# A change to a kernel

A Trainium2 kernel in raw Bass. Each change is traced through the code before it is run; then its result is given, and at the end why.

## The inputs

From the reference program:

~~~python
kernel_name = 'mk_flamingo_gated_d1_seqx_r2_9a6f6f'
~~~

The reference program's inputs, by name, type and shape:

~~~text
x: float32 [4, 1024, 1024]
ctx_1024: float32 [4, 1024, 512]
g_xattn: float32 [1]
g_ffn: float32 [1]
L0_xattn_in_proj_w: float32 [1024, 512]
L0_xattn_conv_w: float32 [1024, 1, 4]
L0_xattn_conv_b: float32 [1024]
L0_xattn_x_proj_w: float32 [64, 1024]
L0_xattn_dt_proj_w: float32 [1024, 32]
L0_xattn_dt_proj_b: float32 [1024]
L0_xattn_A_log: float32 [1024, 16]
L0_xattn_D: float32 [1024]
L0_ffn_router_w: float32 [1024, 16]
L0_ffn_router_b: float32 [16]
L0_ffn_expert_w: float32 [1024, 1024]
L0_ffn_expert_b: float32 [1024]
~~~

## The kernel

This version passes the check below. Parts that the changes do not touch are left out, as marked.

~~~python
from contextlib import ExitStack
import numpy as np
import concourse.bass as bass
from concourse import mybir
ALU = mybir.AluOpType
ACT = mybir.ActivationFunctionType
AX = mybir.AxisListType
F32 = mybir.dt.float32
U32 = mybir.dt.uint32
BF16 = mybir.dt.bfloat16
P = 128
B, L, D = 4, 1024, 1024
DM = 512
KC = DM // P
E = D // P
NS = 16
R = 32
TAPS = 4
HB = 2
T = L // HB
TT = T // P
NC = B * HB
NX = 16
TOPK = B * L // NX
EPS = 1e-5
GN = 2
GQ = NS // GN
G = E * GQ
QN = 2
QG = NS // QN
NQ = 4
QW = NS // NQ
NG = E * QG
NU = E * NS
NST = 8
NDB = 3
BITS = 30
HALO = TAPS - 1
# ... lines 39 to 47 left out
POOL_GROUPS = [g for g in range(NG) if g % QG in (1, 4, 7)]
DVE_GROUPS = [g for g in range(NG) if g not in POOL_GROUPS]
# ... lines 50 to 59 left out
LN2_SLOT = [82 + 16 * t for t in range(TT)]
SQ_SLOT = [s + 1 for s in LN2_SLOT]
RS_SLOT = [s + 2 for s in LN2_SLOT]
XF_SLOT = [s + 5 for s in LN2_SLOT]
# ... lines 64 to 66 left out
LGA_SLOT = [s + 2 for s in LG_SLOT]
SMI_SLOT, EXP_SLOT, SMO_SLOT, ST_SLOT = [LG_SLOT[-1] + 4], [LG_SLOT[-1] + 6], [LG_SLOT[-1] + 8], [LG_SLOT[-1] + 10]
# ... lines 69 to 77 stand in the diff
    tasks = [(j, k) for j, k in at([s + late_by for s in IN_SLOT], g, h) if k > 1]
    if h == 0:
        tasks += [(j, 1) for j, s in enumerate(IN_FIRST) if s + late_by == g - G]
    return tasks
def n(h, K, k):
    return min(h * K + k, NC * K)
def wait(eng, sem, value):
    if value > 0:
        eng.wait_ge(sem, value)
def n_made(groups, h, g):
    return n(h, len(groups), sum(k <= g for k in groups))
def bank_of(h, k):
    return (h * NU + k) % NDB
def mamba_moe(nc, x, ctxT, g_xattn, g_ffn, winT, conv_w, conv_b, xpT, dtpT, dt_b, a_log, dvec,
              router_w, router_b, expert_w, expert_b, consts, row_masks, out):
    with ExitStack() as ctx:
        def sb(name, shape, dt=F32):
            return ctx.enter_context(nc.sbuf_tensor(name, shape, dt))
        def bank(name):
            return ctx.enter_context(nc.psum_tensor(name, [P, 512], F32))
        def sem(name):
            return ctx.enter_context(nc.semaphore(name))
# ... lines 100 to 106 stand in the diff
        cb = sb("cb", [P, E])
        dtb = sb("dtb", [P, E])
        an = sb("an", [P, E * NS])
        dv = sb("dv", [P, E])
        rw = sb("rw", [P, E, NX])
        rb = sb("rb", [1, NX])
        one = sb("one", [1, P])
# ... lines 114 to 116 left out
        ident = con[:]
# ... lines 118 to 121 left out
        ctx_sb = sb("ctx_sb", [P, KC, T])
        xt = sb("xt", [P, TT, D // 2])
        sz = sb("sz", [P, E // 2, T])
        halo = sb("halo", [P, E, HALO])
        halw = [sb(f"halw{i}", [P, E, HALO - i]) for i in range(HALO)]
# ... lines 127 to 133 stand in the diff
        carry = sb("carry", [P, E, NS])
        xr = [sb(f"xr{i}", [P, D]) for i in range(2)]
        xfT = sb("xfT", [P, NPIECE, E // 2, P])
        wk = sb("wk", [P, NRING, T])
        stg = sb("stg", [P, T])
# ... lines 139 to 147 left out
        rs2 = sb("rs2", [P, TT])
# ... lines 149 to 152 left out
        lg = sb("lg", [P, TT, NX])
# ... lines 154 to 157 left out
        small = sb("small", [P, 16])
        bits = sb("bits", [P, 4], U32)
        bbc = sb("bbc", [P, NS, T])
        cbc = sb("cbc", [P, NS, T])
        pairs += [sb(f"states{i}", [P, 2 * QN, T]) for i in range(2, NST // 2)]
        states = [t[:, QN * i:QN * (i + 1), :] for t in pairs for i in range(2)]
        pDec = [bank(f"pDec{i}") for i in range(NDB)]
        pU = bank("pU")
        pY = bank("pY")
        pA = bank("pA")
        pD = bank("pD")
        pM = bank("pM")
# ... lines 170 to 182 left out
        s_x2w = sem("x2_written")
# ... lines 184 to 187 left out
        s_ns = sem("states_summed")
        s_szp = sem("gate_turned")
        s_szs = sem("turned_gate_on_chip")
        s_xfp = sem("xf_transposed")
        s_lgm = sem("logits_done")
        s_lga = sem("logits_on_chip")
        s_xin = sem("xin_ready")
        s_u = sem("u_ready")
        s_low = sem("xproj_on_chip")
        s_sp = sem("step_size_ready")
# ... lines 198 to 203 stand in the diff
        s_hw = sem("halo_products")
        s_hal = sem("halo_added")
        s_bmd = sem("input_ready_dve")
        s_bmp = sem("input_ready_pool")
        s_scan = sem("scan_done")
# ... lines 209 to 211 left out
        s_skip = sem("skip_added")
# ... lines 213 to 218 left out
        s_bn = sem("ln2_steps")
        s_rs2 = sem("ln2_rstd")
        s_sq = sem("ln2_squares")
        s_pr = sem("ln2_pow")
        s_sm = sem("softmax_steps")
        s_sto = sem("scores_ready")
        s_dt = sem("dt_ready")
        s_dcp = sem("dtu_in_psum")
        s_hc = sem("states_times_c")
# ... lines 228 to 233 stand in the diff
        s_mask = sem("masks_in")
        s_big = sem("expert_bias_in")
        s_wk = [sem(f"expert_ring{i}_in") for i in range(NRING)]
        s_wres = sem("expert_weights_in")
        s_moe = sem("product_steps")
        s_pe = sem("product_on_chip")
        s_pw = sem("product_written")
        s_ld = [sem(f"tile{i}_back") for i in range(NSLOT)]
# ... lines 242 to 247 stand in the diff
        def spread(t2):
            return t2[:].rearrange("p (a t) -> p a t", a=1).broadcast_to([P, QN, T])
        def tiles_of(t):
            return [t[:, 2 * i:2 * i + 2, :].rearrange("p s t -> p (s t)") for i in range(t.shape[1] // 2)]
        stage = [x for t in (bbc, *pairs, cbc, sz) for x in tiles_of(t)]
        stage += tiles_of(xt) + [xr[0][:], xr[1][:]] + tiles_of(wk)
# ... lines 254 to 256 left out
        def eT(e):
            return slice(e * P, (e + 1) * P)
        ebias = steps[:].rearrange("p a t -> p (a t)")
        masks = pairs[1][:, 3, :][:, 0:2 * P + NC]
        same_expert = masks[:, 0:P]
        earlier = masks[:, P:2 * P]
# ... lines 263 to 271 stand in the diff
        def _(sp):
            def w(dst, src):
                sp.dma_start(dst, src).then_inc(s_w, 16)
# ... lines 275 to 277 left out
            def load_win(h, j):
                wait(sp, s_in, n(h, E, j - 1))
                sp.dma_start(win[j % 2][:], winT[j]).then_inc(s_win[j % 2], 16)
            def store_x2(h, part):
                if h < NC - 1:
                    wait(sp, s_x2, n(h, E, (part + 1) * (E // 2)))
                    sp.dma_start(x2_dram[h, :, :, part * 512:(part + 1) * 512], xt[:]).then_inc(s_x2w, 16)
# ... lines 285 to 298 left out
            def load_x(h, part):
# ... lines 300 to 303 left out
                else:
                    wait(sp, s_x2w, n(h, 32, 16 * part))
                sp.dma_start(x_last[part if h == NC - 1 else 0][:], x[h].rearrange("(t p) d -> p t d", p=P)[
                    :, :, part * 512:(part + 1) * 512]).then_inc(s_x, 16)
            def load_xr(h, t):
                if h == NC - 1:
                    return
                if t == 0:
                    wait(sp, s_x2w, n(h, 32, 32))
                else:
# ... lines 314 to 320 stand in the diff
                    wait(sp, s_moe, c - NRING + 1)
                    sp.dma_start(wk[:, c % NRING, :], expert_w[k * P:(k + 1) * P, hh * 512:(hh + 1) * 512]) \
                        .then_inc(s_wk[c % NRING], 16)
            def store_unit(h, i):
                if h < NC - 1:
                    wait(sp, s_pe, n(h, 2 * TT, i + 1))
                    sp.dma_start(prod_dram[h, :, i // 2, i % 2 * 512:(i % 2 + 1) * 512], stg[:]).then_inc(s_pw, 16)
# ... lines 328 to 331 left out
            def broadcast(dst, h, row):
# ... lines 333 to 335 left out
            def load_b(h, q):
                wait(sp, s_scan, n(h - 1, NU, NS * (E - 1) + QW * q + QN + 1))
# ... lines 338 to 354 left out
            def side(h, g):
# ... lines 356 to 376 left out
                for i, k in at(UW_SLOT, g, h):
                    store_unit(k, i)
                for i, k in at(STB_SLOT, g, h):
                    store_bc(k)
                for i, k in at(LB_SLOT, g, h):
# ... lines 382 to 389 stand in the diff
            w(con[:], consts)
            for dst, src in ((cw, conv_w), (cb, conv_b), (dtb, dt_b), (dv, dvec), (xp, xpT), (al, a_log),
                             (rw, router_w)):
                w(dst if dst is al else dst[:], src)
            w(rb[:], router_b.rearrange("(a s) -> a s", a=1))
# ... lines 395 to 414 left out
            for h in range(NC):
                half(h)
            sp.wait_ge(s_bmd, n(NC, len(DVE_GROUPS), 0))
# ... lines 418 to 425 stand in the diff
                sp.dma_start(pr[i], prod_dram[h, :, t, :]).then_inc(s_ld[i], 16)
                sp.dma_start(x2b[i], x2_dram[h, :, t, :]).then_inc(s_ld[i], 16)
            sp.wait_ge(s_hc, n(NC, NP, 0))
            sp.wait_ge(s_ns, n(NC, NG, 0))
            sp.wait_ge(s_szp, n(NC, E, 0))
# ... lines 431 to 449 stand in the diff
                wait(pe, s_szs, gates)
# ... lines 451 to 456 left out
                for part in range(KC):
                    mm = pe.matmul(pA[:], win[j % 2][:, part, :], ctx_sb[:, part, :],
                                   start=(part == 0), stop=(part == KC - 1))
                mm.then_inc(s_in, 1)
            def xproj(h, part, gates):
                wait(pe, s_szs, gates)
                if part % 2 == 0:
                    wait(pe, s_u, n(h - 1, 2, part // 2 + 1))
                for e in range(part * 2, part * 2 + 2):
                    mm = pe.matmul(pA[0:2 * R, :], xp[:, e, :], u[h % 2][:, e, :], start=(e == 0), stop=(e == E - 1))
# ... lines 467 to 473 left out
            def sum_states(h, g):
                e, q = divmod(g, QG)
                wait(pe, s_hc, n(h, NP, g // 2 + 1))
                if q == 0:
                    wait(pe, s_x2, n(h, E, e))
                    wait(pe, s_diag, n(h, E, e + 1))
                    for t in range(TT):
                        mm = pe.matmul(pY[:, eT(t)], u[h % 2][:, e, eT(t)], ddiag[:], start=(t == 0), stop=False)
                    mm.then_inc(s_skip, 1)
                for i in range(QN):
                    for t in range(TT):
                        mm = pe.matmul(pY[:, eT(t)], states[g % NST][:, i, eT(t)], ident, start=False,
                                       stop=(q == QG - 1 and i == QN - 1 and t == TT - 1), is_transpose=True)
                mm.then_inc(s_ns, 1)
            def turn_gate(h, e, taps, lows):
# ... lines 489 to 491 left out
                wait(pe, s_szs, n(h, E, e))
                for t in range(TT):
                    mm = pe.transpose(pA[:, eT(t)], sz[:, e % (E // 2), eT(t)], ident)
# ... lines 495 to 510 stand in the diff
                return xfT[:, (h * 2 * TT + f) % NPIECE]
            def logits(h, t, steps_read):
                wait(pe, s_xfT, n(h, 2 * TT, 2 * t + 2))
                wait(pe, s_sp, steps_read)
                pe.matmul(pD[:, 0:NX], one[:], rb[:], start=True, stop=False)
                for f in range(2):
                    piece = piece_of(h, 2 * t + f)
                    for k in range(4):
# ... lines 519 to 540 stand in the diff
                return i, k
            def side(h, g):
# ... lines 543 to 548 left out
                for e, k in at(DTP_SLOT, g, h):
                    f, kf = latest(XFP_SLOT, g)
                    wait(pe, s_xfT, n(h - kf, 2 * TT, f + 1))
# ... lines 552 to 558 left out
            def late(h, g):
                for i, k in at(SUM_SLOT, g, h):
                    sum_states(k, i)
                for e, k in at(SZT_SLOT, g, h):
                    turn_gate(k, e, taps_before(h, g), n(k, 1, 2 if SZT_SLOT[e] > XP_SLOT[0] + G else 1))
# ... lines 564 to 567 left out
                for f, k in at(XFP_SLOT, g, h):
# ... lines 569 to 578 stand in the diff
                pe.wait_ge(s_wf[j], 16)
                for part in range(KC):
                    mm = pe.matmul(pIn[j][:], win_first[j][:, part, :], ctx_sb[:, part, :],
                                   start=(part == 0), stop=(part == KC - 1))
                mm.then_inc(s_in, 1)
            pe.wait_ge(s_w, 16 * NW)
            pe.wait_ge(s_c, 6)
            for e in range(E):
                pe.wait_ge(s_uf, e + 1)
                mm = pe.matmul(pIn[0][0:2 * R, :], xp[:, e, :], u[0][:, e, :], start=(e == 0), stop=(e == E - 1))
# ... lines 589 to 610 stand in the diff
            pe.wait_ge(s_sel, 8)
# ... lines 612 to 617 stand in the diff
                wait(act, s_in, n(h, E, j + 1))
                wait(act, s_skip, n(h - 2, E, j + 1))
                if h % HB == 0:
                    nc.scalar.copy(halo[:, j, :], bank[:, T - HALO:T])
                nc.scalar.activation(u[h % 2][:, j, :], bank[:], ACT.Identity, bias=cb[:, j:j + 1],
                                     scale=cw[:, j, HALO:HALO + 1]).then_inc(s_xin, 1)
# ... lines 624 to 654 left out
            def gate_out(h, e):
# ... lines 656 to 659 left out
                nc.scalar.copy(szT[(e + 1) % 2][:], pA[:]).then_inc(s_szs, 1)
            def row_mean(h, t):
                k = n(h, 3 * TT, 3 * t)
                wait(act, s_xr[t % 2], n(h, 16 * TT // 2, 16 * (t // 2 + 1)))
                nc.scalar.activation(unread[:], xr[t % 2][:], ACT.Copy, accum_out=sums[:, 0, t:t + 1]).then_inc(s_bn, 1)
                act.wait_ge(s_bn, k + 1)
                nc.scalar.activation(nm2[:, t:t + 1], sums[:, 0, t:t + 1], ACT.Copy, scale=-1.0 / D).then_inc(s_bn, 1)
            def row_variance(h, t):
                act.wait_ge(s_bn, n(h, 3 * TT, 3 * t) + 2)
                nc.scalar.activation(unread[:], xr[t % 2][:], ACT.Square, bias=nm2[:, t:t + 1],
                                     accum_out=sums[:, 1, t:t + 1]).then_inc(s_sq, 1)
                act.wait_ge(s_sq, n(h, TT, t + 1))
                nc.scalar.activation(ve2[:, t:t + 1], sums[:, 1, t:t + 1], ACT.Copy, scale=1.0 / D,
                                     bias=EPS).then_inc(s_bn, 1)
# ... lines 674 to 680 stand in the diff
                                                 bias=bias, scale=scale)
# ... lines 682 to 711 stand in the diff
                for e in range(2 * part, 2 * part + 2):
                    gate = sz[:, e % (E // 2), :]
                    nc.scalar.activation(gate, gate, ACT.Silu, bias=ln1[:, h // HB, 1, e:e + 1],
                                         scale=ln1[:, h // HB, 0, e:e + 1]).then_inc(s_sz, 1)
            def logits_out(h, t):
                wait(act, s_lgm, n(h, TT, t + 1))
                if t == 0:
                    wait(act, s_sto, n(h, 1, 0))
                nc.scalar.copy(lg[:, t, :], pD[:, 0:NX]).then_inc(s_lga, 1)
            def router_exp(h):
                wait(act, s_sm, n(h, 3, 1))
                for t in range(TT):
                    z = nc.scalar.activation(lg[:, t, :], lg[:, t, :], ACT.Exp, bias=mx[:, t:t + 1])
                z.then_inc(s_ex, 1)
            def scores(h):
                wait(act, s_sm, n(h, 3, 3))
                for t in range(TT):
                    z = nc.scalar.activation(S_tok[:, t, h, :], lg[:, t, :], ACT.Copy, scale=rc[:, t:t + 1])
                z.then_inc(s_sto, 1)
            def late(h, g):
# ... lines 732 to 737 left out
                for t, k in at(XF_SLOT, g, h):
                    norm_x2(k, t)
                for t, k in at(LN2_SLOT, g, h):
# ... lines 741 to 745 left out
                for _, k in at(EXP_SLOT, g, h):
                    router_exp(k)
# ... lines 748 to 757 stand in the diff
                        diagonal(k, e)
                    for j, k in at_in(XIN_AT, h, g):
                        xin_ready(k, j)
                    for _, k in at(LOW_SLOT, g, h):
                        low(k)
                    for e, k in at(DCP_SLOT, g, h):
                        dtu_copy(k, e)
                    late(h, g)
                    steps_due = at(SP_SLOT, g, h)
                    silus = at(SILU_SLOT, g, h)
                    gates = at(SZ_SLOT, g, h)
                    for e, k in steps_due:
                        softplus(k, e)
                    for part, k in silus:
                        silu_u(k, part)
                    for part, k in gates:
                        gate_silu(k, part)
                    if steps_due or silus or gates:
                        nc.scalar.preload_act_table_set(EXP)
# ... lines 777 to 789 left out
            low(0, pIn[0])
# ... lines 791 to 806 stand in the diff
                if i == 0:
# ... lines 808 to 810 left out
                dst = u[h % 2][:, j, HALO - i:T]
                nc.vector.scalar_tensor_tensor(out=dst, in0=bank[:, 0:T - HALO + i], scalar=cw[:, j, i:i + 1], in1=dst,
                                               op0=ALU.mult, op1=ALU.add).then_inc(s_cv, 1)
            def times_b(h, g):
                e, q = divmod(g, QG)
# ... lines 816 to 818 left out
                wait(dve, s_ns, n(h, NG, g - NST + 1))
                nc.vector.tensor_tensor(states[g % NST], spread(pU), bbc[:, QN * q:QN * (q + 1), :], ALU.mult) \
                    .then_inc(s_bmd, 1)
# ... lines 822 to 860 left out
            def ln1_variance(rows, pairs):
                dve.wait_ge(s_ln1, 2 * pairs)
                nc.vector.tensor_scalar(ve1[:, rows, :], mv1[:, rows, :, 1], EPS, None, ALU.add).then_inc(s_ln1v, 1)
            def ln1_bias(rows, k):
                dve.wait_ge(s_rs1, k)
                nc.vector.scalar_tensor_tensor(out=ln1[:, rows, 1, :], in0=mv1[:, rows, :, 0], scalar=-1.0,
                                               in1=ln1[:, rows, 0, :], op0=ALU.mult, op1=ALU.mult).then_inc(s_ln1b, 1)
                dve.wait_ge(s_ln1b, k)
# ... lines 869 to 875 stand in the diff
                dve.wait_ge(s_bn, k + 1)
                nc.vector.memset(small[:, 15:16], 0.0)
                nc.vector.bn_aggr(mv2[:, t, :], stats[0][:, t, :, :].rearrange("p a s -> p (a s)")).then_inc(s_bn, 1)
                dve.wait_ge(s_bn, k + 2)
                nc.vector.tensor_scalar(nm2[:, t:t + 1], mv2[:, t, 0:1], -1.0, None, ALU.mult)
                nc.vector.tensor_scalar(ve2[:, t:t + 1], mv2[:, t, 1:2], EPS, None, ALU.add).then_inc(s_bn, 1)
            def softmax_in(h):
                dve.wait_ge(s_lga, n(h, TT, TT))
                nc.vector.tensor_reduce(mx[:], lg[:], AX.X, ALU.max, negate=True).then_inc(s_sm, 1)
            def softmax_out(h):
                wait(dve, s_ex, n(h, 1, 1))
                nc.vector.tensor_reduce(sm[:], lg[:], AX.X, ALU.add).then_inc(s_sm, 1)
                dve.wait_ge(s_sm, n(h, 3, 2))
                wait(dve, s_sto, n(h, 1, 0))
                nc.vector.reciprocal(rc[:], sm[:]).then_inc(s_sm, 1)
# ... lines 891 to 899 stand in the diff
                    softmax_out(k)
# ... lines 901 to 908 stand in the diff
                    for i in range(GN):
                        if h < NC:
                            scan_of(h, GN * g + i)
                        if i == 0:
                            add_xs(h, g)
                    for i in range(HALO):
                        for j, k in at_in(CONV_AT + min(i, 1), h, g):
                            conv(k, j, i)
                    late(h, g)
                    if h == 0 and g in LATE_STATS:
                        ln1_stats(LATE_STATS[g])
                    if h == 0 and g == 8:
                        ln1_variance(slice(1, B), 2 * E)
                    if h == 0 and g == 10:
                        ln1_bias(slice(1, B), 2)
# ... lines 924 to 933 left out
            nc.vector.scalar_tensor_tensor(out=csc[:, 2:3], in0=csc[:, 0:1], scalar=tg[:, 0:1], in1=csc[:, 1:2],
                                           op0=ALU.mult, op1=ALU.add).then_inc(s_c, 1)
# ... lines 936 to 944 left out
                    ln1_bias(slice(0, 1), 1)
# ... lines 946 to 975 stand in the diff
            dve.wait_ge(s_sel, 1)
            nc.vector.tensor_tensor_scan(cum, ones, eqm, 0.0, ALU.mult, ALU.add).then_inc(s_sel, 2)
            dve.wait_ge(s_sp2, 1)
            nc.vector.tensor_scalar(small[:, 3:4], pD[:, 2:3], -1.0, float(TOPK), ALU.mult, ALU.add).then_inc(s_sel, 1)
            dve.wait_ge(s_sel, 4)
            nc.vector.tensor_tensor(small[:, 4:5], small[:, 3:4], pD[:, 4:5], ALU.subtract).then_inc(s_sel, 1)
            dve.wait_ge(s_sel, 5)
            nc.vector.scalar_tensor_tensor(out=sele, in0=cum, scalar=small[:, 4:5], in1=eqm,
                                           op0=ALU.is_le, op1=ALU.mult).then_inc(s_sel, 1)
# ... lines 985 to 987 left out
            nc.vector.tensor_tensor(sele, sele, srt, ALU.mult).then_inc(s_sel, 1)
            dve.wait_ge(s_sp2, 2)
            nc.vector.tensor_scalar(coef, pY[:, 0:TT * NC].rearrange("p (t c) -> p t c", t=TT), tg[:, 1:2], None,
# ... lines 991 to 1018 stand in the diff
            for i in range(NC * TT):
# ... lines 1020 to 1023 left out
        def _(pool):
            def step_times_u(h, e):
                wait(pool, s_sp, n(h, E, e + 1))
                wait(pool, s_dcp, n(h, E, e - 1))
                nc.gpsimd.tensor_tensor(dtu[e % 2][:], dt[e % 2], u[h % 2][:, e, :], ALU.mult).then_inc(s_dt, 1)
            def times_b(h, g):
                e, q = divmod(g, QG)
# ... lines 1031 to 1033 left out
                wait(pool, s_ns, n(h, NG, g - NST + 1))
# ... lines 1035 to 1046 left out
            def add_halo(h, part):
                blocks = slice(part * (E // 2), (part + 1) * (E // 2))
                done = (h // HB * 2 + part) * HALO
                wait(pool, s_cv, n(h, HALO * E, HALO * E // 2 * (part + 1)))
                for i in range(HALO):
                    tap = cw[:, blocks, i:i + 1].broadcast_to([P, E // 2, HALO - i])
                    nc.gpsimd.tensor_tensor(halw[i][:, blocks, :], halo[:, blocks, i:HALO], tap, ALU.mult).then_inc(s_hw, 1)
                for i in range(HALO):
                    pool.wait_ge(s_hw, done + i + 1)
                    if i:
                        pool.wait_ge(s_hal, done + i)
                    dst = u[h % 2][:, blocks, 0:HALO - i]
                    nc.gpsimd.tensor_tensor(dst, dst, halw[i][:, blocks, :], ALU.add).then_inc(s_hal, 1)
            def rstd2(h, t):
                wait(pool, s_bn, n(h, 3 * TT, 3 * t + 3))
                nc.gpsimd.tensor_tensor(rs2[:, t:t + 1], ve2[:, t:t + 1], mhalf[:], ALU.pow).then_inc(s_pr, 1)
                pool.wait_ge(s_pr, n(h, TT, t + 1))
                nc.gpsimd.tensor_tensor(nb2[:, t:t + 1], nm2[:, t:t + 1], rs2[:, t:t + 1], ALU.mult).then_inc(s_rs2, 1)
            def late(h, g):
                for i, k in at(CM_SLOT, g, h):
# ... lines 1067 to 1074 stand in the diff
                    late(h, g)
                    for e, k in at(DTU_SLOT, g, h):
                        step_times_u(k, e)
                    if h == 0 and g == 8:
                        ln1_rstd(slice(1, B), 2)
                    for part, k in at(HALO_SLOT, g, h):
                        if k % HB:
                            add_halo(k, part)
# ... lines 1083 to 1087 left out
            step_times_u(0, 0)
            pool.wait_ge(s_ln1, 2 * (STAGED_C - NS // 4))
# ... lines 1090 to 1097 stand in the diff
    early = same & (seg[:, None] < seg[None, :])
    of = seg[:, None] == np.arange(NC)[None, :]
# ... lines 1100 to 1102 left out
def kernel(**inputs):
# ... lines 1104 to 1106 left out
    ctx = a["ctx_1024"].reshape(NC, T, KC, P).transpose(0, 3, 2, 1)
    arrays = {
        "x": a["x"].reshape(NC, T, D),
# ... lines 1110 to 1135 left out
~~~

## The check

Each version is built for the chip and then run in the instruction-level simulator with its race detector on. The run must end, and the outputs must be finite and agree with the reference within bounds. A version can fail by a data race, a semaphore race, a deadlock, NaN or inf, wrong values, a read of memory that it has not written, or a refusal by the build. The simulator fills memory that was never written with NaN and refuses most reads of bytes that still belong to an earlier tile.

## Change 1, to the kernel above

~~~diff
--- before.py
+++ after.py
@@ -69,9 +69,11 @@
 UNIT_SLOT = [104 + 8 * i for i in range(2 * TT)]
 STEP_SLOT = [s + k for s in UNIT_SLOT for k in (0, 1, 1, 2, 3, 3, 4, 5)]
 UO_SLOT = [s + 7 for s in UNIT_SLOT]
-SLOTTED = 2
+REST = 8
+SLOTTED = 4
 NRING, NPIECE = 5, 3
-NSLOT, NEARLY = 15, 9
+NSLOT = 9
+NBACK = (NC - 1) * TT - 2
 def at(slots, g, h):
     return [(i, h - s // G) for i, s in enumerate(slots) if s % G == g and 0 <= h - s // G < NC]
 def at_in(late_by, h, g):
@@ -100,7 +102,8 @@
         bc_dram = nc.dram_tensor("bc_scratch", [NC + 1, 2 * NS, T], F32, kind="Internal").ap()
         x2_dram = nc.dram_tensor("x2_scratch", [NC, P, TT, D], F32, kind="Internal").ap()
         prod_dram = nc.dram_tensor("product_scratch", [NC, P, TT, D], F32, kind="Internal").ap()
-        win = [sb(f"win{i}", [P, KC, P]) for i in range(2)]
+        winb = sb("winb", [P, 2, KC, P])
+        win = [winb[:, i] for i in range(2)]
         xp = sb("xp", [P, E, 2 * R])
         dtp = [sb(f"dtp{i}", [R, P]) for i in range(2)]
         cw = sb("cw", [P, E, TAPS])
@@ -127,7 +130,8 @@
         u = [sb(f"u{i}", [P, E, T]) for i in range(2)]
         steps = sb("steps", [P, 2, T])
         dt = [steps[:, i, :] for i in range(2)]
-        dtu = [sb(f"dtu{i}", [P, T]) for i in range(2)]
+        dtub = sb("dtub", [P, 2, T])
+        dtu = [dtub[:, i] for i in range(2)]
         szT = [sb(f"szT{i}", [P, T]) for i in range(2)]
         xpr = sb("xpr", [2 * R, T])
         pairs = [sb(f"states{i}", [P, 2 * QN, T]) for i in range(2)]
@@ -198,6 +202,7 @@
         s_dec = sem("decay_ready")
         s_xf = sem("xf_ready")
         s_xfT = sem("xfT_ready")
+        s_xfTv = sem("xfT_ready_dve")
         s_sz = sem("gate_ready")
         s_ex = sem("router_exp")
         s_cv = sem("conv_taps")
@@ -228,6 +233,7 @@
         s_x2 = sem("x2_ready")
         s_srt = sem("scores_turned")
         s_b = sem("search_step")
+        s_off = sem("count_compared")
         s_cnt = sem("counts_summed")
         s_sel = sem("selection_step")
         s_sp2 = sem("selection_sums")
@@ -242,6 +248,7 @@
         s_o1 = sem("product_biased")
         s_o = sem("tile_done")
         s_st = [sem(f"out{i}_written") for i in range(NSLOT + 1)]
+        LAST, LATE = NC - 1, NC - 2
         block = ctx.enter_context(nc.Block())
         NW = 11
         EXP = "exp_and_others"
@@ -263,9 +270,12 @@
         seg_of = masks[:, 2 * P:2 * P + NC]
         x_last = [xt, ctx_sb]
         wres = bbc[:].rearrange("p s t -> p (s t)").rearrange("p (k d) -> p k d", k=E)
-        product_last = tiles_of(wk) + [xr[0][:], xr[1][:]]
-        p_last = [*pDec, pM]
-        back = [x for t in (cbc, pairs[2], pairs[3], u[0], sz, bbc, u[1]) for x in tiles_of(t)]
+        product_end = {LATE: [None, None, xr[0][:], xr[1][:]],
+                       LAST: tiles_of(wk)[:2] + [winb[:].rearrange("p i k t -> p (i k t)"), dtub[:].rearrange("p i t -> p (i t)")]}
+        p_turn = [pD, pA, pDec[0], pDec[1]]
+        p_end = [pM, pDec[2], pDec[0], pDec[1]]
+        units_end = [(LATE, i) for i in range(SLOTTED, 2 * TT)] + [(LAST, i) for i in range(2 * TT)]
+        back = [x for t in (cbc, pairs[2], pairs[3], u[0], sz) for x in tiles_of(t)]
         pr, x2b = back[0::2], back[1::2]
         srt, junk, gtm, eqm, cum, sele, ones = (pairs[i // 4][:, i % 4, :] for i in range(7))
         @block.sync
@@ -314,7 +324,7 @@
                     wait(sp, s_xfp, n(h, 2 * TT, 2 * (t - 1)))
                 sp.dma_start(xr[t % 2][:], x2_dram[h, :, t, :]).then_inc(s_xr[t % 2], 16)
             def load_step(h, i):
-                if h < NC - 1:
+                if h < LATE or (h == LATE and i < SLOTTED * E):
                     c = n(h, 2 * TT * E, i)
                     k = i % E
                     hh = i // E % 2
@@ -382,8 +392,8 @@
                     load_b(k, i)
                 for i, k in at(LC_SLOT, g, h):
                     load_c(k, i)
-            def half(h):
-                for g in range(G):
+            def half(h, slots=G):
+                for g in range(slots):
                     side(h, g)
             load_ctx(0)
             sp.dma_start(win_first[0], winT[0]).then_inc(s_wf[0], 16)
@@ -418,8 +428,8 @@
             sp.wait_ge(s_bmp, n(NC, len(POOL_GROUPS), 0))
             for k in range(E):
                 sp.dma_start(wres[:, k, :], expert_w[k * P:(k + 1) * P, :]).then_inc(s_wres, 16)
-            for h in range(NC, NC + 2):
-                half(h)
+            half(NC, REST)
+            store_unit(LATE, SLOTTED - 1)
             def load_back(i):
                 h, t = divmod(i, TT)
                 sp.wait_ge(s_pw, 16 * 2 * (i + 1))
@@ -431,19 +441,16 @@
             sp.wait_ge(s_x2w, n(NC - 1, 32, 0))
             sp.dma_start(masks, row_masks).then_inc(s_mask, 16)
             sp.dma_start(ebias, expert_b.rearrange("(a f) -> a f", a=1).broadcast_to([P, D])).then_inc(s_big, 16)
-            for i in range(NEARLY):
-                load_back(i)
-            sp.wait_ge(s_moe, n(NC, 2 * TT * E, 0))
-            for i in range(NEARLY, NSLOT):
+            for i in range(NSLOT):
                 load_back(i)
             for i in range(NC * TT):
                 h, t = divmod(i, TT)
                 sp.wait_ge(s_o, i + 1)
-                slot = i % NSLOT if h < NC - 1 else NSLOT
-                sp.dma_start(out[h, t * P:(t + 1) * P, :], product_last[t] if h == NC - 1 else pr[slot]).then_inc(s_st[slot], 16)
+                slot = i % NSLOT if i < NBACK else NSLOT
+                sp.dma_start(out[h, t * P:(t + 1) * P, :], pr[slot] if i < NBACK else product_end[h][t]).then_inc(s_st[slot], 16)
             for i in range(NSLOT):
-                sp.wait_ge(s_st[i], 16 * len(range(i, NC * TT - TT, NSLOT)))
-            sp.wait_ge(s_st[NSLOT], 16 * TT)
+                sp.wait_ge(s_st[i], 16 * len(range(i, NBACK, NSLOT)))
+            sp.wait_ge(s_st[NSLOT], 16 * (NC * TT - NBACK))
         @block.tensor
         def _(pe):
             def inproj(h, j, gates):
@@ -495,16 +502,48 @@
                 mm.then_inc(s_szp, 1)
             def turn_xf(h, f, steps_read, logits_before):
                 t = f // 2
-                last = h == NC - 1
                 wait(pe, s_xf, n(h, TT, t + 1))
                 wait(pe, s_sp, steps_read)
                 wait(pe, s_lga, logits_before)
-                wait(pe, s_xfT, n(h, 2 * TT, max(f - 1, 0) if last else f))
-                if last and f == 1:
-                    wait(pe, s_szs, n(NC, E, 0))
+                wait(pe, s_xfT, n(h, 2 * TT, f))
                 for k in range(4):
-                    mm = pe.transpose((pA if last and f % 2 else pD)[:, eT(k)], xr[t % 2][:, eT(4 * (f % 2) + k)], ident)
+                    mm = pe.transpose(pD[:, eT(k)], xr[t % 2][:, eT(4 * (f % 2) + k)], ident)
                 mm.then_inc(s_xfp, 1)
+            def turn_end(h, f):
+                t = f // 2
+                pe.wait_ge(s_xf, n(h, TT, t + 1))
+                if h == LATE:
+                    pe.wait_ge(s_sp, n(NC, E, 0))
+                    pe.wait_ge(s_szs, n(NC, E, 0))
+                    pe.wait_ge(s_xfT, n(h, 2 * TT, 6))
+                    pe.wait_ge(s_lga, n(h, TT, 2))
+                elif f < 2:
+                    pe.wait_ge(s_scan, n(NC, NU, 0))
+                elif f < 4:
+                    pe.wait_ge(s_xfT, n(LAST, 2 * TT, 0))
+                elif f % 2:
+                    pe.wait_ge(s_xfTv, f // 2 - 1)
+                else:
+                    pe.wait_ge(s_xfT, n(LAST, 2 * TT, f // 2 - 1))
+                bank = p_turn[(f - 6 if h == LATE else f + 2) % 4]
+                for k in range(4):
+                    mm = pe.transpose(bank[:, eT(k)], xr[t % 2][:, eT(4 * (f % 2) + k)], ident)
+                mm.then_inc(s_xfp, 1)
+            def logits_end(h, t):
+                if h == LATE:
+                    pe.wait_ge(s_bmd, n(NC, len(DVE_GROUPS), 0))
+                    pe.wait_ge(s_xfT, n(h, 2 * TT, 2 * t + 2))
+                else:
+                    pe.wait_ge(s_xfT, n(LAST, 2 * TT, t + 1))
+                    pe.wait_ge(s_xfTv, t + 1)
+                at_end = t - 2 if h == LATE else t + 2
+                dst = pU[:, at_end * NX:(at_end + 1) * NX]
+                pe.matmul(dst, one[:], rb[:], start=True, stop=False)
+                for f in range(2):
+                    piece = piece_of(h, 2 * t + f)
+                    for k in range(4):
+                        mm = pe.matmul(dst, piece[:, k, :], rw[:, 4 * f + k, :], start=False, stop=(f == 1 and k == 3))
+                mm.then_inc(s_lgm, 1)
             def piece_of(h, f):
                 if h == NC - 1:
                     return u[1][:, f, :].rearrange("p (k t) -> p k t", k=4)
@@ -519,22 +558,27 @@
                         mm = pe.matmul(pD[:, 0:NX], piece[:, k, :], rw[:, 4 * f + k, :],
                                        start=False, stop=(f == 1 and k == 3))
                 mm.then_inc(s_lgm, 1)
-            def product_step(h, i, bank=pM):
+            def product_step(h, i):
                 unit, k = divmod(i, E)
                 t, hh = divmod(unit, 2)
                 c = n(h, 2 * TT * E, i)
                 if k == 0:
-                    wait(pe, s_pe, n(h, 2 * TT, unit) if bank is pM else 0)
+                    wait(pe, s_pe, n(h, 2 * TT, unit))
                 if k % 4 == 0:
                     wait(pe, s_xfT, n(h, 2 * TT, 2 * t + k // 4 + 1))
-                if h == NC - 1:
+                wait(pe, s_wk[c % NRING], 16 * (c // NRING + 1))
+                pe.matmul(pM[:], piece_of(h, 2 * t + k // 4)[:, k % 4, :], wk[:, c % NRING, :],
+                          start=(k == 0), stop=(k == E - 1)).then_inc(s_moe, 1)
+            def product_end_step(j):
+                unit, k = divmod(j, E)
+                h, i = units_end[unit]
+                t, hh = divmod(i, 2)
+                if j == 0:
                     pe.wait_ge(s_wres, 16 * E)
-                    weights = wres[:, k, hh * 512:(hh + 1) * 512]
-                else:
-                    wait(pe, s_wk[c % NRING], 16 * (c // NRING + 1))
-                    weights = wk[:, c % NRING, :]
-                pe.matmul(bank[:], piece_of(h, 2 * t + k // 4)[:, k % 4, :], weights, start=(k == 0), stop=(k == E - 1)) \
-                    .then_inc(s_moe, 1)
+                if k == 0:
+                    pe.wait_ge(s_pe, n(LATE, 2 * TT, SLOTTED + max(unit - len(p_end) + 1, 0)))
+                pe.matmul(p_end[unit % len(p_end)][:], piece_of(h, 2 * t + k // 4)[:, k % 4, :],
+                          wres[:, k, hh * 512:(hh + 1) * 512], start=(k == 0), stop=(k == E - 1)).then_inc(s_moe, 1)
             def latest(slots, g):
                 when, i, k = max(((s % G) if (s % G) <= g else (s % G) - G, i, s // G + (0 if (s % G) <= g else 1))
                                  for i, s in enumerate(slots))
@@ -569,10 +613,10 @@
                     t, kt = latest(LG_SLOT, g)
                     turn_xf(k, f, steps_read, n(h - kt, TT, t + 1))
                 for i, k in at(STEP_SLOT, g, h):
-                    if k < NC - 1 or i < SLOTTED * 2 * E:
+                    if k < LATE or (k == LATE and i < SLOTTED * E):
                         product_step(k, i)
-            def half(h):
-                for g in range(G):
+            def half(h, slots=G):
+                for g in range(slots):
                     side(h, g)
             pe.wait_ge(s_ctx, 16)
             for j in range(E):
@@ -589,22 +633,30 @@
             mm.then_inc(s_xp, 1)
             dtproj(0, 0)
             dtproj(0, 1)
-            for h in range(NC + 2):
+            for h in range(NC):
                 half(h)
+            half(NC, REST)
+            logits_end(LATE, 2)
+            turn_end(LATE, 6)
+            turn_end(LATE, 7)
+            turn_end(LAST, 0)
+            turn_end(LAST, 1)
+            logits_end(LATE, 3)
+            for t in range(1, TT):
+                turn_end(LAST, 2 * t)
+                turn_end(LAST, 2 * t + 1)
+                logits_end(LAST, t - 1)
+            logits_end(LAST, TT - 1)
             pe.wait_ge(s_sto, n(NC, 1, 0))
             pe.wait_ge(s_mask, 16)
             pe.wait_ge(s_x2, n(NC, E, 0))
             for j in range(TT):
                 mm = pe.transpose(pY[:, eT(j)], S_tok[:, j, :, :].rearrange("p c s -> p (c s)"), ident)
             mm.then_inc(s_srt, 1)
-            pe.wait_ge(s_scan, n(NC, NU, 0))
-            pe.wait_ge(s_pe, n(NC - 1, 2 * TT, 2 * SLOTTED))
-            rest = range(SLOTTED * 2 * E, 2 * TT * E)
             for i in range(BITS):
-                pe.wait_ge(s_b, i * 4 + (2 + 2))
+                pe.wait_ge(s_b, 2 + 3 * i + 2)
                 pe.matmul(pD[:, 0:1], same_expert, small[:, 0:1], start=True, stop=True).then_inc(s_cnt, 1)
-                for k in rest[i * len(rest) // BITS:(i + 1) * len(rest) // BITS]:
-                    product_step(NC - 1, k, p_last[k // E % len(p_last)])
+                product_end_step(i)
             pe.wait_ge(s_sel, 3)
             pe.matmul(pD[:, 2:3], same_expert, small[:, 1:2], start=True, stop=True)
             pe.matmul(pD[:, 4:5], earlier, cum[:, T - 1:T], start=True, stop=True).then_inc(s_sp2, 1)
@@ -612,6 +664,8 @@
             for j in range(TT):
                 mm = pe.matmul(pY[:, j * NC:(j + 1) * NC], sele[:, eT(j)], seg_of, start=True, stop=True)
             mm.then_inc(s_sp2, 1)
+            for j in range(BITS, len(units_end) * E):
+                product_end_step(j)
         @block.scalar
         def _(act):
             def xin_ready(h, j, bank=pA):
@@ -674,7 +728,7 @@
             def norm_x2(h, t):
                 wait(act, s_rs2, n(h, TT, t + 1))
                 bias, scale = nb2[:, t:t + 1], rs2[:, t:t + 1]
-                if h == NC - 1:
+                if h == LAST:
                     act.wait_ge(s_xfp, n(h, 2 * TT, 2 * (t - 1)))
                     for part in range(2):
                         z = nc.scalar.activation(xr[t % 2][:, part * 512:(part + 1) * 512], x_last[part][:, t, :], ACT.Identity,
@@ -682,30 +736,37 @@
                 else:
                     z = nc.scalar.activation(xr[t % 2][:], xr[t % 2][:], ACT.Identity, bias=bias, scale=scale)
                 z.then_inc(s_xf, 1)
-            def xfT_out(h, f):
+            def xfT_out(h, f, bank=pD):
                 wait(act, s_xfp, n(h, 2 * TT, f + 1))
-                if h == NC - 1:
-                    if f == 0:
-                        act.wait_ge(s_skip, n(h, E, E))
-                    nc.scalar.copy(u[1][:, f, :], (pA if f % 2 else pD)[:]).then_inc(s_xfT, 1)
-                else:
-                    p = n(h, 2 * TT, f)
-                    t0, f0 = divmod(p - NPIECE, 2)
-                    wait(act, s_lgm, t0 + 1)
-                    wait(act, s_moe, (2 * t0 + 1) * E + 4 * (f0 + 1))
-                    nc.scalar.copy(xfT[:, p % NPIECE].rearrange("p k t -> p (k t)"), pD[:]).then_inc(s_xfT, 1)
-            def unit_out(h, i, bank=pM):
+                p = n(h, 2 * TT, f)
+                t0, f0 = divmod(p - NPIECE, 2)
+                wait(act, s_lgm, t0 + 1)
+                wait(act, s_moe, (2 * t0 + 1) * E + 4 * (f0 + 1))
+                nc.scalar.copy(xfT[:, p % NPIECE].rearrange("p k t -> p (k t)"), bank[:]).then_inc(s_xfT, 1)
+            def xfT_last(f):
+                act.wait_ge(s_xfp, n(LAST, 2 * TT, f + 1))
+                if f == 0:
+                    act.wait_ge(s_skip, n(NC, E, 0))
+                nc.scalar.copy(u[1][:, f, :], p_turn[(f + 2) % 4][:]).then_inc(s_xfT, 1)
+            def unit_out(h, i):
                 done = n(h, 2 * TT, i)
                 wait(act, s_moe, E * (done + 1))
-                if h == NC - 1:
-                    t = i // 2
-                    if t >= 2:
-                        act.wait_ge(s_xfp, n(NC, 2 * TT, 0))
-                    dst = product_last[t][:, i % 2 * 512:(i % 2 + 1) * 512]
+                wait(act, s_pw, 16 * done)
+                nc.scalar.copy(stg[:], pM[:]).then_inc(s_pe, 1)
+            def unit_end(j):
+                h, i = units_end[j]
+                act.wait_ge(s_moe, E * (n(h, 2 * TT, i) + 1))
+                if j == 0:
+                    act.wait_ge(s_xfp, n(NC, 2 * TT, 0))
+                nc.scalar.copy(product_end[h][i // 2][:, i % 2 * 512:(i % 2 + 1) * 512], p_end[j % len(p_end)][:]) \
+                    .then_inc(s_pe, 1)
+            def logits_end(h):
+                act.wait_ge(s_lgm, n(h, TT, TT))
+                if h == LAST:
+                    act.wait_ge(s_sto, n(h, 1, 0))
+                    nc.scalar.copy(lg[:].rearrange("p t s -> p (t s)"), pU[:, 2 * NX:6 * NX]).then_inc(s_lga, TT)
                 else:
-                    wait(act, s_pw, 16 * done)
-                    dst = stg[:]
-                nc.scalar.copy(dst, bank[:]).then_inc(s_pe, 1)
+                    nc.scalar.copy(lg[:, 2:4, :].rearrange("p t s -> p (t s)"), pU[:, 0:2 * NX]).then_inc(s_lga, 2)
             def gate_silu(h, part):
                 wait(act, s_zx[part % 2], n(h, 32, 16 * (part // 2 + 1)))
                 act.wait_ge(s_ln1b, 2 if h >= HB else 1)
@@ -748,10 +809,9 @@
                 for _, k in at(ST_SLOT, g, h):
                     scores(k)
                 for i, k in at(UO_SLOT, g, h):
-                    if k < NC - 1 or i < 2 * SLOTTED:
-                        unit_out(k, i)
-            def half(h):
-                for g in range(G):
+                    unit_out(k, i)
+            def half(h, slots=G):
+                for g in range(slots):
                     if h < NC:
                         decays(h, g)
                     for e, k in at(DIAG_SLOT, g, h):
@@ -791,16 +851,41 @@
             softplus(0, 0)
             nc.scalar.preload_act_table_set(EXP)
             dtu_copy(0, 0)
-            for h in range(NC + 2):
+            for h in range(NC):
                 half(h)
-            for i in range(2 * SLOTTED, 2 * TT):
-                unit_out(NC - 1, i, p_last[i % len(p_last)])
-            for i in range(NSLOT, (NC - 1) * TT):
+            half(NC, REST)
+            xfT_out(LATE, 6, p_turn[0])
+            xfT_out(LATE, 7, p_turn[1])
+            norm_x2(LAST, 0)
+            norm_x2(LAST, 1)
+            xfT_last(0)
+            logits_end(LATE)
+            norm_x2(LAST, 2)
+            router_exp(LATE)
+            xfT_last(2)
+            scores(LATE)
+            norm_x2(LAST, 3)
+            xfT_last(4)
+            xfT_last(6)
+            logits_end(LAST)
+            router_exp(LAST)
+            scores(LAST)
+            def load_again(i):
                 h, t = divmod(i, TT)
                 slot = i % NSLOT
                 act.wait_ge(s_st[slot], 16 * (i // NSLOT))
-                nc.scalar.dma_start(pr[slot], prod_dram[h, :, t, :]).then_inc(s_ld[slot], 16)
+                if i < NBACK:
+                    nc.scalar.dma_start(pr[slot], prod_dram[h, :, t, :]).then_inc(s_ld[slot], 16)
                 nc.scalar.dma_start(x2b[slot], x2_dram[h, :, t, :]).then_inc(s_ld[slot], 16)
+            act.wait_ge(s_pw, 16 * n(LATE, 2 * TT, SLOTTED))
+            act.wait_ge(s_x2w, n(LAST, 32, 0))
+            again = iter(range(NSLOT, (NC - 1) * TT))
+            for j in range(len(units_end)):
+                unit_end(j)
+                for _ in range(2 if j > 5 else 0):
+                    load_again(next(again))
+            for i in again:
+                load_again(i)
         @block.vector
         def _(dve):
             def conv(h, j, i, bank=pA):
@@ -869,7 +954,8 @@
             def ln2_stats(h, t):
                 k = n(h, 3 * TT, 3 * t)
                 dve.wait_ge(s_x2, n(h, E, E))
-                dve.wait_ge(s_rs2, n(h, TT, t))
+                if t == 0:
+                    dve.wait_ge(s_rs2, n(h, TT, 0))
                 for i in range(2):
                     z = nc.vector.bn_stats(stats[0][:, t, i, :], x_last[i][:, t, :])
                 z.then_inc(s_bn, 1)
@@ -891,9 +977,6 @@
             def late(h, g):
                 for e, k in at(Y_SLOT, g, h):
                     y_out(k, e)
-                for t, k in at(LN2_SLOT, g, h):
-                    if k == NC - 1:
-                        ln2_stats(k, t)
                 for _, k in at(SMI_SLOT, g, h):
                     softmax_in(k)
                 for _, k in at(SMO_SLOT, g, h):
@@ -901,8 +984,8 @@
             def add_xs(h, g):
                 for e, k in at(X2_SLOT, g, h):
                     add_x(k, e)
-            def half(h):
-                for g in range(G):
+            def half(h, slots=G):
+                for g in range(slots):
                     for i, k in at(BM_SLOT, g, h):
                         if i in DVE_GROUPS:
                             times_b(k, i)
@@ -946,30 +1029,42 @@
             for i in range(E - 1, 10):
                 ln1_stats(i)
             ln1_stats(10)
-            for h in range(NC + 2):
+            for h in range(NC):
                 half(h)
-            thr, bit, cand, step = (bits[:, i:i + 1] for i in range(4))
+            half(NC, REST)
+            def xfT_last(f):
+                dve.wait_ge(s_xfp, n(LAST, 2 * TT, f + 1))
+                nc.vector.tensor_copy(u[1][:, f, :], p_turn[(f + 2) % 4][:]).then_inc(s_xfTv, 1)
+            for t in range(TT):
+                ln2_stats(LAST, t)
+            xfT_last(1)
+            softmax_in(LATE)
+            xfT_last(3)
+            softmax_out(LATE)
+            xfT_last(5)
+            xfT_last(7)
+            softmax_in(LAST)
+            softmax_out(LAST)
+            thr, cand, other, off = (bits[:, i:i + 1] for i in range(4))
+            dve.wait_ge(s_ns, n(NC, NG, 0))
+            nc.vector.memset(ones, 1.0)
+            nc.vector.memset(cand, 1 << (BITS - 1))
+            nc.vector.memset(other, 3 << (BITS - 2)).then_inc(s_b, 1)
             dve.wait_ge(s_srt, 1)
-            dve.wait_ge(s_ns, n(NC, NG, 0))
             nc.vector.tensor_copy(srt, pY[:]).then_inc(s_b, 1)
-            nc.vector.memset(thr, 0)
-            nc.vector.memset(ones, 1.0)
-            nc.vector.memset(bit, 1 << (BITS - 1)).then_inc(s_b, 1)
-            def search(i):
-                dve.wait_ge(s_b, i * 4 + 2)
-                nc.vector.tensor_tensor(cand, thr, bit, ALU.bitwise_or).then_inc(s_b, 1)
-                dve.wait_ge(s_b, i * 4 + 3)
+            for i in range(BITS):
+                bit = 1 << (BITS - 1 - i)
+                dve.wait_ge(s_b, 2 + 3 * i)
+                if i:
+                    nc.vector.tensor_scalar(other, cand, bit >> 1, None, ALU.bitwise_xor)
                 nc.vector.tensor_scalar(junk, srt, cand.bitcast(F32), 0.0, ALU.is_ge, ALU.add,
-                                        accum_out=small[:, 0:1]).then_inc(s_b, 1)
+                                        accum_out=small[:, 0:1]).then_inc(s_b, 2)
                 dve.wait_ge(s_cnt, i + 1)
-                nc.vector.scalar_tensor_tensor(out=step, in0=pD[:, 0:1], scalar=float(TOPK), in1=bit,
-                                               op0=ALU.is_ge, op1=ALU.mult).then_inc(s_b, 1)
-                dve.wait_ge(s_b, i * 4 + 5)
-                nc.vector.tensor_scalar(bit, bit, 1, None, ALU.logical_shift_right)
-                nc.vector.tensor_tensor(thr, thr, step, ALU.bitwise_or).then_inc(s_b, 1)
-            for i in range(BITS):
-                search(i)
-            dve.wait_ge(s_b, BITS * 4 + 2)
+                nc.vector.tensor_scalar(off, pD[:, 0:1], float(TOPK), float(bit), ALU.is_lt, ALU.mult).then_inc(s_off, 1)
+                dve.wait_ge(s_off, i + 1)
+                nc.vector.tensor_tensor(thr if i == BITS - 1 else cand, cand if i == BITS - 1 else other, off,
+                                        ALU.bitwise_xor).then_inc(s_b, 1)
+            dve.wait_ge(s_b, 2 + 3 * BITS)
             thf = thr.bitcast(F32)
             nc.vector.tensor_scalar(gtm, srt, thf, 0.0, ALU.is_gt, ALU.add, accum_out=small[:, 1:2])
             nc.vector.tensor_scalar(eqm, srt, thf, None, ALU.is_equal).then_inc(s_sel, 1)
@@ -991,28 +1086,32 @@
                                     ALU.mult).then_inc(s_sel, 1)
             dve.wait_ge(s_sel, 9)
             dve.wait_ge(s_big, 16)
+            def product_at(i):
+                h, t = divmod(i, TT)
+                return pr[i % NSLOT] if i < NBACK else product_end[h][t]
             def biased(i):
                 h, t = divmod(i, TT)
-                slot = i % NSLOT
-                if h == NC - 1:
-                    dve.wait_ge(s_pe, n(NC, 2 * TT, 0))
-                    product = product_last[t]
+                if i < NBACK:
+                    dve.wait_ge(s_ld[i % NSLOT], 32 * (i // NSLOT + 1))
                 else:
-                    dve.wait_ge(s_ld[slot], 32 * (i // NSLOT + 1))
-                    product = pr[slot]
+                    dve.wait_ge(s_pe, n(h, 2 * TT, 2 * t + 2))
+                product = product_at(i)
                 nc.vector.tensor_tensor(product, product, ebias, ALU.add).then_inc(s_o1, 1)
             def finish(i):
                 h, t = divmod(i, TT)
                 slot = i % NSLOT
                 dve.wait_ge(s_o1, i + 1)
                 scale = coef[:, t, h:h + 1]
-                if h == NC - 1:
+                product = product_at(i)
+                if h == LAST:
                     for part in range(2):
-                        product = product_last[t][:, part * 512:(part + 1) * 512]
-                        z = nc.vector.scalar_tensor_tensor(out=product, in0=product, scalar=scale, in1=x_last[part][:, t, :],
+                        half_of = product[:, part * 512:(part + 1) * 512]
+                        z = nc.vector.scalar_tensor_tensor(out=half_of, in0=half_of, scalar=scale, in1=x_last[part][:, t, :],
                                                            op0=ALU.mult, op1=ALU.add)
                 else:
-                    z = nc.vector.scalar_tensor_tensor(out=pr[slot], in0=pr[slot], scalar=scale, in1=x2b[slot],
+                    if i >= NBACK:
+                        dve.wait_ge(s_ld[slot], 32 * (i // NSLOT) + 16)
+                    z = nc.vector.scalar_tensor_tensor(out=product, in0=product, scalar=scale, in1=x2b[slot],
                                                        op0=ALU.mult, op1=ALU.add)
                 z.then_inc(s_o, 1)
             biased(0)
@@ -1067,8 +1166,8 @@
                     times_c(k, i)
                 for t, k in at(RS_SLOT, g, h):
                     rstd2(k, t)
-            def half(h):
-                for g in range(G):
+            def half(h, slots=G):
+                for g in range(slots):
                     for i, k in at(BM_SLOT, g, h):
                         if i in POOL_GROUPS:
                             times_b(k, i)
@@ -1090,8 +1189,11 @@
             for i in POOL_GROUPS:
                 if BM_SLOT[i] < 0:
                     times_b(0, i)
-            for h in range(NC + 2):
+            for h in range(NC):
                 half(h)
+            half(NC, REST)
+            for t in range(TT):
+                rstd2(LAST, t)
 def _row_masks():
     seg, ex = np.arange(P) // NX, np.arange(P) % NX
     same = ex[:, None] == ex[None, :]
~~~

### Trace

1. The diff, hunk by hunk.
- Constants: `REST = 8`, `SLOTTED` 2 to 4, `NSLOT` 15 to 9, `NBACK = 26`. The line `NRING, NPIECE = 5, 3` is unchanged.
- Buffers: `win` and `dtu` become views of `winb` and `dtub`. New semaphores are `s_xfTv` and `s_off`.
- Tables: `product_end`, `p_turn`, `p_end`, `units_end`, and `back` without `bbc` and `u[1]`.
- sync: expert weights stop at `LATE` step 32, `half(NC, REST)`, `store_unit(LATE, 3)`, and new reload and store indices.
- tensor: `turn_end`, `logits_end`, `product_end_step`, and a straight tail in place of the last two halves.
- scalar: `xfT_out` takes a bank; `xfT_last`, `unit_end`, `logits_end` and a tail are added.
- vector: `ln2_stats` moves to the tail, odd `xfT_last` copies are added, and the search becomes three `s_b` counts a bit.
- pool: `rstd2(LAST, t)` moves to the tail.

2. Sizes. T = 512, TT = 4, E = 8, NC = 8, G = 64, `LATE` = 6, `LAST` = 7. `back` has 8 (cbc) + 2 + 2 + 4 (u[0]) + 2 (sz) = 18 tiles, so 9 pairs, equal to `NSLOT`. `winb` and `dtub` each flatten to 1024 floats, one product tile. `units_end` has 4 + 8 = 12 units, 96 steps. These agree.

3. What does `half(NC, REST)` still run? At h = 8, g = 0..7 it runs slots 128..135 of chunk 6 and 64..71 of chunk 7. `UNIT_SLOT[3]` = 128, with steps at 128..133 and its `UO_SLOT` at 135, so unit 3 of `LATE` is computed and copied. `XF_SLOT[3]` = 135, so `norm_x2(LATE, 3)` also runs. The first omitted unit is 4, at slot 136. The slotted part therefore ends as `SLOTTED = 4` says.

4. The search. The vector engine raises `s_b` to 2 before bit 0. The count adds 2, giving 4, which is tensor's `2 + 3 * i + 2`; the xor gives 5 = 2 + 3. The middle trip i = 15 starts at 47 and ends at 50; the last, i = 29, starts at 89 and ends at 92 = 2 + 3 * 30. `other` holds the candidate with the next bit set, `off` removes the tested bit when the count is short, and i = 29 writes `thr`. The arithmetic holds.

5. Bank rotation of `turn_end`. `LATE` f = 6, 7 use pD and pA. `LAST` f = 0..7 use pDec0, pDec1, pD, pA, then the same four again. Trip f = 4 waits `s_xfT` 57, the copy of f = 0; f = 7 waits `s_xfTv` 2, the copy of f = 3. Each reused bank has been read.

6. Does `s_moe` permit the two `xfT_out` calls in the scalar tail? The quoted waits are `t0, f0 = divmod(p - NPIECE, 2)`, `wait(act, s_lgm, t0 + 1)` and `wait(act, s_moe, (2 * t0 + 1) * E + 4 * (f0 + 1))`.
- For `xfT_out(LATE, 6, ...)`, p = 6*8 + 6 = 54, p - 3 = 51, t0 = 25, f0 = 1. It needs `s_lgm` 26 and `s_moe` 51*8 + 8 = 416.
- For `xfT_out(LATE, 7, ...)`, p = 55, p - 3 = 52, t0 = 26, f0 = 0. It needs `s_lgm` 27 and `s_moe` 53*8 + 4 = 428.

7. What value can `s_moe` have by then? Slotted steps run only under `if k < LATE or (k == LATE and i < SLOTTED * E)`. That is 6 chunks of 64 steps plus 32 steps: 384 + 32 = 416. The first call passes exactly; the second lacks 12. The missing increments can come only from `product_end_step`, whose `.then_inc(s_moe, 1)` is the only other one in the printed tensor code.

8. Can tensor reach `product_end_step` first? Its tail order is `logits_end(LATE, 2)`, `turn_end(LATE, 6)`, `turn_end(LATE, 7)`, `turn_end(LAST, 0)`, `turn_end(LAST, 1)`, `logits_end(LATE, 3)`, and much later the bit loop holding the first `product_end_step(i)`. `logits_end(LATE, 3)` executes `pe.wait_ge(s_xfT, n(h, 2 * TT, 2 * t + 2))` = 48 + 8 = 56. The 56th increment of `s_xfT` is the copy in `xfT_out(LATE, 7, ...)`, the one held in step 6. The vector copies raise `s_xfTv`, not `s_xfT`, and scalar's `xfT_last` copies lie after the held call on the same queue. Even before that, `turn_end(LAST, 0)` needs `s_xf` 29 from `norm_x2(LAST, 0)`, also behind the held call.

9. Is the 428 merely an over-strict count? The ring slot of piece 55 is 55 % 3 = 1, the same as piece 52 (`LATE`, f = 4), since 52 % 3 = 1. Piece 52 is read by units 4 and 5 of `LATE`, which `units_end` moves to the end. Four pieces, f = 4..7, must be live at once and the ring has three. The wait correctly guards live data. `piece_of` takes the `u[1]` branch only for `h == NC - 1`, so chunk 6 really uses the ring.

10. Does the old code show that the formula itself is sound? There `LATE` ran all 64 steps in slots through `half(NC + 1)`, so units 4 and 5 supplied counts 417..432 on a queue not blocked by chunk 6's last logits. The removed slotted steps are what fed this wait.

11. Another place: `pU`. Scalar's `logits_end(LATE)` reads columns 0..31 after `s_lgm` 28, while tensor's `logits_end(LAST, 0)` writes columns 32..47 after `s_xfT` 57 and `s_xfTv` 1. The copy that gives 57 comes before the `pU` read on scalar, and no printed wait holds tensor for that read. The Trainium skill's PSUM page says two engines in one bank and quadrant collide even at disjoint columns. This is a possible bank conflict, but it lies beyond the block of step 8 and is never reached.

12. A further place: pool's `rstd2(LAST, 3)` rewrites `rs2[:, 3:4]` and `nb2[:, 3:4]` that scalar's `norm_x2(LATE, 3)` reads. Vector's tail waits `s_rs2` 28 and `s_x2` 64, neither plainly after that read; part of the slot tables is left out, so the order stays undecided. It ranks as a possible race only.

13. Weighing. The cycle of steps 6 to 8 is certain on every schedule: scalar waits for `s_moe` 428 with 416 available, and tensor, the only source of more, waits for scalar's later increments. Vector then stalls at `xfT_last(1)`, whose `s_xfp` 58 never arrives. The possible races of steps 11 and 12 rank below it. The forecast is a hang.

Verdict before the run: it deadlocks (chance of passing: 3 in 100).

### Result

The version failed with a data race.

~~~text
RaceCondition: Single-core race (core 0)
WRITE(rs2) without proper synchronization with prior op READ(rs2) which is Activation instruction #1791, but this WRITE is only synchronized with Activation instructions through #1789.
Prior Instruction I-14274 : ACT Activation wait:S[ln2_rstd]>=28 out=[dt.float32@xr1_set:[[1024, 128], [1, 1024]]] in=[dt.float32@xr1_set:[[1024, 128], [1, 1024]], dt.float32@nb2_set+3:[[4, 128], [1, 1]], dt.float32@rs2_set+3:[[4, 128], [1, 1]], 0] func=ActivationFunctionType.Identity  update:S[xf_ready]++1
Current Instruction I-21270 :  PL TensorTensor wait:S[ln2_steps]>=96 out=[dt.float32@rs2_set+3:[[4, 128], [1, 1]]] in=[dt.float32@ve2_set+3:[[4, 128], [1, 1]], dt.float32@mhalf_set:[[1, 128], [1, 1]]] op=AluOpType.pow  update:S[ln2_pow]++1
~~~

## Trying a fix

Step 12: pool's `rs2` write, waiting `ln2_steps` 96, is unordered after Activation's `norm_x2(LATE, 3)`, `ln2_rstd` 28; pool needs `s_xf` 28. Steps 6 to 9: `s_moe` 428 still blocks; piece 7 goes into drained `stg`, costing no space. Step 11: `pU` gains `s_lga` 28.

~~~diff
--- before.py
+++ after.py
@@ -535,4 +535,5 @@
                     pe.wait_ge(s_xfT, n(h, 2 * TT, 2 * t + 2))
                 else:
+                    pe.wait_ge(s_lga, n(LAST, TT, 0))
                     pe.wait_ge(s_xfT, n(LAST, 2 * TT, t + 1))
                     pe.wait_ge(s_xfTv, t + 1)
@@ -548,4 +549,6 @@
                 if h == NC - 1:
                     return u[1][:, f, :].rearrange("p (k t) -> p k t", k=4)
+                if h == LATE and f == 2 * TT - 1:
+                    return stg[:].rearrange("p (k t) -> p k t", k=4)
                 return xfT[:, (h * 2 * TT + f) % NPIECE]
             def logits(h, t, steps_read):
@@ -856,5 +859,7 @@
             half(NC, REST)
             xfT_out(LATE, 6, p_turn[0])
-            xfT_out(LATE, 7, p_turn[1])
+            act.wait_ge(s_xfp, n(LATE, 2 * TT, 2 * TT))
+            act.wait_ge(s_pw, 16 * n(LATE, 2 * TT, SLOTTED))
+            nc.scalar.copy(stg[:], p_turn[1][:]).then_inc(s_xfT, 1)
             norm_x2(LAST, 0)
             norm_x2(LAST, 1)
@@ -1193,4 +1198,5 @@
                 half(h)
             half(NC, REST)
+            pool.wait_ge(s_xf, n(LAST, TT, 0))
             for t in range(TT):
                 rstd2(LAST, t)
~~~

`s_xf` 28 orders every LATE read of `rs2` and `nb2` before pool's rewrite. `stg` is free at `s_pw` 832, and its copy still supplies `s_xfT` 56, so the cycle opens without a fourth ring slot. `s_lga` 28 comes after only `turn_end(LAST, 0)`, so it adds no cycle. The remaining risk is a further fault in the tail, or a hidden alias of `stg` in a left-out line; passing is still more likely than not. Chance of passing: 72 in 100.

The patched version passed the check.

The pass confirms the four edits together; none was tested alone, and the patched version was not run on a chip. The `s_xf` wait cures the reported race. It gives up overlap of `rstd2(LAST, 0)` with `norm_x2(LATE, 3)`, and scalar now waits for the `stg` store. "After only `turn_end(LAST, 0)`" is false: `s_lga` 28 also needs `s_lgm` 28, from `logits_end(LATE, 3)`, which stands earlier on tensor and adds no cycle.

## Why change 1 failed

A buffer may be rewritten only after its last reader has completed. The writer's own count, `s_rs2` 28, shows that the value was written, not that scalar read it. Before, the read ran in slot 135 of chunk 6 and the write in slot 132 of chunk 7, 61 slots later; vector's `softmax_in(LATE)`, which waits `s_lga` 28, likely stood between, though its slot is not printed.

The deciding rule is the checker's, in the message; the Trainium skill's big-picture page agrees that engines run independently unless a semaphore orders them. A chip could normalize rows of chunk 6 with chunk 7's values (not run).

The rule for the second fault is that a wait must be fed by work that does not itself wait behind it. The slotted steps of `LATE` units 4 and 5 fed the ring's guard before the change moved them to the end.

The trace in hindsight. Step 12 named the right pair, then left the order "undecided" and ranked it "a possible race only". Step 13 ranked the hang first because it is certain, but did not ask whether pool reaches its write all the same. The printed tails show that it does: all four `ln2_stats(LAST, t)` precede vector's blocked `xfT_last(1)`, only t = 0 still waits `s_rs2`, and pool's tail waits for nothing the hang withholds. An unordered pair needs no unlucky timing to be reported.

The cycle of steps 6 to 8 recounts correctly (428 needed, 416 available), and step 9 holds too. Step 10 has a slip that changes nothing: the last step slot is 165, so the old steps of `LATE` ended in `half(NC)`, not in `half(NC + 1)`. The failing run stopped at the race and never showed the hang. The patched version removes the cycle by copying that piece into `stg` with no `s_moe` wait.

Step 11's unordered `pU` read and write also holds on the printed waits, though no message reported it. The patched version orders it with `s_lga` 28.

To carry over. When slotted work moves to a straight tail, check that each rewrite of a buffer is ordered after its last readers, directly or through waits on other queues, and not just after its last writer. Before ranking a hang first, check whether an unordered pair can execute on queues that the hang does not block.
